# Startup reordered with biases spread by DMA, new PSUM rooms for the first two steps, and retuned tail of the GRU kernel

A Trainium2 kernel in Tile, reviewed for correctness before it was run.

## The reference

~~~python
import numpy as np
import jax
import jax.numpy as jnp
def _softmax(x, axis=-1):
    return jax.nn.softmax(x, axis=axis)
def _gelu(x):
    return jax.nn.gelu(x, approximate=True)
def _silu(x):
    return jax.nn.silu(x)
def _sigmoid(x):
    return jax.nn.sigmoid(x)
def _layernorm(x, axis=-1, eps=1e-05):
    m = jnp.mean(x, axis=axis, keepdims=True)
    v = jnp.var(x, axis=axis, keepdims=True)
    return (x - m) / jnp.sqrt(v + eps)
def _scatter_add(tgt, idx, src, axis=0):
    return tgt.at[idx].add(src)
def _segment_sum(src, seg, n):
    return jax.ops.segment_sum(src, seg, n)
kernel_name = 'mk_cond_resid_d1_seqx_r2_fb1bed'
def setup_inputs(seed: int=0):
    np.random.seed(seed)
    _w = jnp.asarray
    def _rec_inputs():
        import jax
        import jax.numpy as jnp
        _rk = jax.random.key(seed)
        x = -0.000125 + 0.9999 * jax.random.normal(jax.random.fold_in(_rk, 1), (64, 128, 512), jnp.float32)
        _lenS = 128 - jax.random.randint(jax.random.fold_in(_rk, 7), (64,), 0, max(1, 128 // 4) + 1, jnp.int32)
        _lenS2 = 128 - jax.random.randint(jax.random.fold_in(_rk, 8), (64,), 0, max(1, 128 // 4) + 1, jnp.int32)
        cond_1024 = -0.00493535 + 1.00056 * jax.random.normal(jax.random.fold_in(_rk, 11), (64, 512), jnp.float32)
        return (x, cond_1024)
    x, cond_1024 = _rec_inputs()
    def _L0_cond_setup():
        import jax, jax.numpy as jnp
        import numpy as np
        INPUT_DIM = 512
        HIDDEN_DIM = 512
        CHUNK_SIZE = 4
        def _linear_params(key, fan_in, fan_out):
            kw, kb = jax.random.split(key)
            bound = 1.0 / np.sqrt(fan_in)
            W = jax.random.uniform(kw, (fan_in, fan_out), jnp.float32, -bound, bound)
            b = jax.random.uniform(kb, (fan_out,), jnp.float32, -bound, bound)
            return (W, b)
        def _gru_forward(x, h0, Wz, bz, Wr, br, Wh, bh, Wp, bp):
            B, T, D = x.shape
            t = jnp.arange(T)
            do_prop = ((t + 1) % CHUNK_SIZE == 0) & (t < T - 1)
            xs = jnp.transpose(x, (1, 0, 2))
            def step(h, inp):
                x_t, prop = inp
                comb = jnp.concatenate([x_t, h], axis=-1)
                z = jax.nn.sigmoid(comb @ Wz + bz)
                r = jax.nn.sigmoid(comb @ Wr + br)
                comb2 = jnp.concatenate([x_t, r * h], axis=-1)
                h_cand = jnp.tanh(comb2 @ Wh + bh)
                h_new = (1.0 - z) * h + z * h_cand
                h_next = jnp.where(prop, jnp.tanh(h_new @ Wp + bp), h_new)
                return (h_next, h_new)
            _, ys = jax.lax.scan(step, h0, (xs, do_prop))
            return jnp.transpose(ys, (1, 0, 2))
        key = jax.random.key(seed)
        ks = jax.random.split(key, 6)
        x = jax.random.normal(ks[0], (64, 256, INPUT_DIM), jnp.float32)
        h0 = jax.random.normal(ks[1], (64, HIDDEN_DIM), jnp.float32)
        Wz, bz = _linear_params(ks[2], INPUT_DIM + HIDDEN_DIM, HIDDEN_DIM)
        Wr, br = _linear_params(ks[3], INPUT_DIM + HIDDEN_DIM, HIDDEN_DIM)
        Wh, bh = _linear_params(ks[4], INPUT_DIM + HIDDEN_DIM, HIDDEN_DIM)
        Wp, bp = _linear_params(ks[5], HIDDEN_DIM, HIDDEN_DIM)
        return {'x': x, 'h0': h0, 'Wz': Wz, 'bz': bz, 'Wr': Wr, 'br': br, 'Wh': Wh, 'bh': bh, 'Wp': Wp, 'bp': bp}
    _L0_cond_all = _L0_cond_setup()
    _L0_cond_in = {k: v for k, v in _L0_cond_all.items() if k in ('Wz', 'bz', 'Wr', 'br', 'Wh', 'bh', 'Wp', 'bp')}
    del _L0_cond_all
    return {'x': x, 'cond_1024': cond_1024, 'L0_cond_Wz': _L0_cond_in['Wz'], 'L0_cond_bz': _L0_cond_in['bz'], 'L0_cond_Wr': _L0_cond_in['Wr'], 'L0_cond_br': _L0_cond_in['br'], 'L0_cond_Wh': _L0_cond_in['Wh'], 'L0_cond_bh': _L0_cond_in['bh'], 'L0_cond_Wp': _L0_cond_in['Wp'], 'L0_cond_bp': _L0_cond_in['bp']}
def reference(x, cond_1024, L0_cond_Wz, L0_cond_bz, L0_cond_Wr, L0_cond_br, L0_cond_Wh, L0_cond_bh, L0_cond_Wp, L0_cond_bp):
    import jax
    import jax.numpy as jnp
    def _L0_cond_ref(x, h0, Wz, bz, Wr, br, Wh, bh, Wp, bp):
        import jax, jax.numpy as jnp
        import numpy as np
        INPUT_DIM = 512
        HIDDEN_DIM = 512
        CHUNK_SIZE = 4
        def _linear_params(key, fan_in, fan_out):
            kw, kb = jax.random.split(key)
            bound = 1.0 / np.sqrt(fan_in)
            W = jax.random.uniform(kw, (fan_in, fan_out), jnp.float32, -bound, bound)
            b = jax.random.uniform(kb, (fan_out,), jnp.float32, -bound, bound)
            return (W, b)
        def _gru_forward(x, h0, Wz, bz, Wr, br, Wh, bh, Wp, bp):
            B, T, D = x.shape
            t = jnp.arange(T)
            do_prop = ((t + 1) % CHUNK_SIZE == 0) & (t < T - 1)
            xs = jnp.transpose(x, (1, 0, 2))
            def step(h, inp):
                x_t, prop = inp
                comb = jnp.concatenate([x_t, h], axis=-1)
                z = jax.nn.sigmoid(comb @ Wz + bz)
                r = jax.nn.sigmoid(comb @ Wr + br)
                comb2 = jnp.concatenate([x_t, r * h], axis=-1)
                h_cand = jnp.tanh(comb2 @ Wh + bh)
                h_new = (1.0 - z) * h + z * h_cand
                h_next = jnp.where(prop, jnp.tanh(h_new @ Wp + bp), h_new)
                return (h_next, h_new)
            _, ys = jax.lax.scan(step, h0, (xs, do_prop))
            return jnp.transpose(ys, (1, 0, 2))
        return _gru_forward(x, h0, Wz, bz, Wr, br, Wh, bh, Wp, bp)
    x = x + _L0_cond_ref(x, cond_1024, L0_cond_Wz, L0_cond_bz, L0_cond_Wr, L0_cond_br, L0_cond_Wh, L0_cond_bh, L0_cond_Wp, L0_cond_bp)
    return x
_drawn_inputs = setup_inputs
def setup_inputs(seed=0):
    import zlib
    import numpy as np
    out = dict(_drawn_inputs(seed))
    spreads = {}
    factors = {'L0_cond_bz': 28.431,
     'L0_cond_Wr': 23.515,
     'L0_cond_br': 64.0,
     'L0_cond_bh': 4.394,
     'L0_cond_bp': 7.723}
    for name, (base, spread) in spreads.items():
        noise = np.random.default_rng([zlib.crc32(name.encode()), seed]).standard_normal(out[name].shape)
        drawn = base * np.exp(spread * noise) if base else spread * noise
        out[name] = jnp.asarray(drawn.astype(out[name].dtype))
    for name, factor in factors.items():
        out[name] = (out[name] * factor).astype(out[name].dtype)
    return out
~~~

## The kernel before

This version passed the check below.

~~~python
from contextlib import ExitStack
import concourse.bass as bass
import concourse.tile as tile
from concourse import mybir
from concourse.bass import ts
from concourse.masks import make_identity
from concourse._compat import with_exitstack
F32 = mybir.dt.float32
BF16 = mybir.dt.bfloat16
U16 = mybir.dt.uint16
AF = mybir.ActivationFunctionType
ALU = mybir.AluOpType
PSUM = bass.MemoryType.PSUM
@with_exitstack
def kernel_body(
    ctx: ExitStack,
    tc: tile.TileContext,
    x: bass.AP,
    h0: bass.AP,
    Wz: bass.AP,
    bz: bass.AP,
    Wr: bass.AP,
    br: bass.AP,
    Wh: bass.AP,
    bh: bass.AP,
    Wp: bass.AP,
    bp: bass.AP,
    out: bass.AP,
):
    nc = tc.nc
    B, T, D = x.shape
    H = h0.shape[1]
    P = 128
    S = 2
    V = B // S
    NQ = P // V
    J = H // NQ
    C = 2
    K = D // P
    Q4 = 4
    CHUNK = 4
    FIRST = 2
    LAST = T // Q4 - 1
    R, Z, H_ = range(3)
    assert V * NQ == P and D == H and J == P and T % 8 == 0
    const = ctx.enter_context(tc.tile_pool(name="const", bufs=1))
    xrp = ctx.enter_context(tc.tile_pool(name="xr", bufs=2))
    one = ctx.enter_context(tc.tile_pool(name="one", bufs=1))
    xtp = ctx.enter_context(tc.tile_pool(name="xt", bufs=2))
    mbp = ctx.enter_context(tc.tile_pool(name="mb", bufs=3))
    two = ctx.enter_context(tc.tile_pool(name="two", bufs=2))
    ps_c = ctx.enter_context(tc.tile_pool(name="ps_c", bufs=1, space=PSUM))
    ctx.enter_context(tc.manual_schedule())
    zeros = one.tile([P, 4 * J], BF16, tag="cq", name="zeros")
    nc.vector.memset(zeros, 0.0)
    ones = const.tile([1, V], F32, name="ones")
    nc.gpsimd.memset(ones, 1.0)
    ident = const.tile([B, B], F32, name="ident")
    make_identity(nc, ident)
    wx = const.tile([P, K, 3, H], F32, name="wx")
    wh = [const.tile([P, K, H], F32, name=f"wh_{i}") for i in range(3)]
    wp = const.tile([P, K, H], F32, name="wp")
    tw_all = const.tile([P, 3, S * NQ * 3 * J // 2], F32, name="tw")
    tw = {
        n: tw_all[:, n - 2].rearrange("p (a q g u) -> p a q g u", a=S, q=NQ, g=3) for n in (2, 3, 4)
    }
    d5 = const.tile([P, S, NQ, 3, J // 2], F32, name="d5")
    din = const.tile([P, 3, NQ, 3, J // 4], F32, name="din")
    tt = const.tile([P, 7, 3, NQ, 3, J // 4], F32, name="tt")
    gates_in = (Wr, Wz, Wh)
    bias_row = tw_all.rearrange("p a b -> p (a b)")[0:1, : 3 * H].rearrange("p (i n) -> p i n", i=3)
    def part(q):
        return slice(q * V, (q + 1) * V)
    def load_x(tile_, t0, n, j=0, engs=(nc.sync, nc.sync)):
        for h in range(S):
            for q in (0, 2, 1, 3):
                engs[q // 2].dma_start(
                    out=tile_[part(q), j : j + n, h, :], in_=x[ts(h, V), t0 : t0 + n, ts(q, J)]
                )
    def load_w(wt, w, k0=0, k1=K, engs=(nc.sync, nc.sync)):
        for q in (0, 2, 1, 3):
            engs[q // 2].dma_start(
                out=wt[part(q), k0:k1, :],
                in_=w[q * P + k0 * V : q * P + k1 * V, :].rearrange("(k e) n -> e k n", e=V),
            )
    both_queues = (nc.sync, nc.scalar)
    xr = {}
    def new_xr(g):
        xr[g] = xrp.tile([P, Q4, S, J], F32, tag="xr", name=f"xr_{g}")
    def load_step(t, engs=both_queues):
        for q in (0, 2, 1, 3):
            engs[q // 2].dma_start(
                out=xr[0][part(q), t], in_=x[:, t, ts(q, J)].rearrange("(h b) u -> b h u", h=S)
            )
    def load_wx(i, k0, k1):
        nc.sync.dma_start(
            out=wx[:, k0:k1, i, :],
            in_=gates_in[i][:D].rearrange("(p k) n -> p k n", k=K)[:, k0:k1],
        )
    h_init = two.tile([P, S, J], F32, tag="h", name="h_init")
    bias_x = const.tile([P, C, S, 3, J // 2], F32, name="bias_x")
    bias_p = const.tile([P, S, J], F32, name="bias_p")
    new_xr(0)
    x_rows = one.tile([P, Q4, S, J], F32, tag="xs0", name="x_rows")[:B].rearrange(
        "b t h u -> b (t h u)"
    )
    for t in range(2):
        both_queues[t].dma_start(out=x_rows[:, ts(t, D)], in_=x[:, t, :])
    for k0 in (0, 2):
        load_wx(R, k0, k0 + 2)
    for i, b in enumerate((br, bh, bz)):
        nc.gpsimd.dma_start(out=bias_row[:, i, :], in_=b.rearrange("(o n) -> o n", o=1))
    dummy = const.tile([1, 1], F32, name="dummy")
    nc.scalar.activation(dummy, ones[:, 0:1], AF.Sigmoid)
    for i in (Z, H_):
        load_wx(i, 0, K)
    load_step(2, (nc.sync, nc.sync))
    held = const.tile([1, 1], F32, name="held")
    nc.gpsimd.tensor_copy(held, wx[0:1, 2, R, 0:1])
    for h in range(S):
        nc.gpsimd.dma_start(
            out=h_init[:, h, :],
            in_=h0[ts(h, V), :].rearrange("b (q j) -> q b j", q=NQ),
        )
    def load_wh(i):
        load_w(wh[i], gates_in[i][D:], engs=both_queues)
    xs = {}
    def load_xs(g):
        if g * Q4 < T:
            xs[g] = one.tile([P, Q4, S, J], F32, tag=f"xs{g % 2}", name=f"xs_{g}")
            load_x(xs[g], g * Q4, Q4)
    def later_loads():
        new_xr(1)
        load_x(xr[1], Q4, Q4)
        for t in range(2):
            for h in range(S):
                nc.sync.dma_start(
                    out=xr[0][:, t, h, :], in_=x[ts(h, V), t, :].rearrange("b (q u) -> q b u", q=NQ)
                )
        load_xs(2)
        load_w(wp, Wp)
        for q in range(NQ):
            nc.sync.dma_start(
                out=bias_p[part(q)],
                in_=bp.rearrange("(o d c j) -> c o d j", o=1, d=2, c=2)[q % 2].broadcast_to(
                    [V, S, J]
                ),
            )
    P_ = 3
    rec = [ps_c.tile([P, 2, 2, J], F32, name=f"rec_{n}") for n in ("0", "1", "z")]
    z = rec[2][:, 1]
    def gate_ps(i, h):
        return rec[2][:, 0] if i == Z else rec[h][:, 0 if i == R else 1]
    scratch = [ps_c.tile([P, 4 * J], F32, name=f"scratch_{n}") for n in "qraxy"]
    q_ps, r_ps, a_ps, *x_two = (
        s[:, : 3 * J].rearrange("p (m h v) -> p m h v", m=2, h=S) for s in scratch
    )
    q_bank, r_bank, a_bank, *x_banks = range(5)
    r_ = scratch[r_bank][:, 3 * J :]
    def quarters(v):
        return v.rearrange("p n (d c j) -> p c n d j", d=2, c=2)
    def spread(bank, rows, which):
        bank = bank.rearrange("p (i d j) -> p i d j", i=2, d=2)
        for h in range(S):
            for c in range(2):
                nc.tensor.matmul(
                    bank[part(2 * h + c), 0 : len(which)],
                    lhsT=ones,
                    rhs=quarters(bias_row[:, rows])[:, c],
                    start=True,
                    stop=True,
                )
        for j, i in enumerate(which):
            nc.scalar.copy(
                bias_x[:, :, :, i, :].rearrange("p n d u -> p d n u"),
                bank[:, j].rearrange("p d (n u) -> p d n u", n=C),
            )
    bias0 = bias_x[:, 0]
    bias_d = const.tile([P, S, 3, J // 2], F32, name="bias_d")
    def idle(n):
        for i in range(n):
            nc.tensor.matmul(
                rec[i // NQ % 3].rearrange("p a d n -> p (a d n)")[part(i % NQ)],
                lhsT=zeros[:, :V],
                rhs=zeros,
                start=True,
                stop=True,
            )
    def products(ps, h, left, rhs, start=False):
        for c in range(2):
            nc.tensor.matmul(
                ps[part(2 * h + c)],
                lhsT=left,
                rhs=rhs(c),
                start=start,
                stop=True,
                skip_group_check=True,
            )
    def gate(i, h, lT, w):
        for k in range(K):
            products(gate_ps(i, h), h, lT[:, h, ts(k, V)], lambda c: quarters(w)[:, c, k])
            yield S * J
    def product(ps, h, lT, w, k, start=False):
        c0, s0 = divmod(k, C)
        products(
            ps.rearrange("p (d j) -> p d j", d=2),
            h,
            lT[:, c0, s0 * B + h * V : s0 * B + (h + 1) * V],
            lambda c: quarters(w)[:, c, k],
            start,
        )
    def crossed(dst, h, i, func):
        for d in range(2):
            nc.scalar.activation(dst[ts(d, 2 * V)], gate_ps(i, h)[ts(h, 2 * V), d, :], func)
    def turn(dst, src):
        nc.vector.transpose(out=dst, in_=src)
    def new_T(tag, name):
        return two.tile([P, S, P], F32, tag=tag, name=name)
    xT = {}
    def join_x(g, i):
        if g * Q4 >= T:
            return
        if g not in xT:
            xT[g] = xtp.tile([P, Q4, C, P], F32, tag="xT", name=f"xT_{g}")
        src = xr[g] if g < FIRST else xs[g]
        nc.vector.transpose(
            out=xT[g][:, i].rearrange("p c (a h b) -> p h (c a) b", a=S, h=S),
            in_=src[:, i].rearrange("p h (e k) -> p h k e", k=K),
        )
    def turn_rows(t, bank):
        if 0 not in xT:
            xT[0] = xtp.tile([P, Q4, C, P], F32, tag="xT", name="xT_0")
        for k in range(K):
            nc.tensor.transpose(
                bank[:, ts(k, B)],
                x_rows[:, ts(t, D)].rearrange("b (p k) -> b k p", k=K)[:, k],
                ident,
            )
        nc.vector.tensor_copy(xT[0][:, t].rearrange("p c n -> p (c n)"), bank[:, : K * B])
    def outer(kb, nb, ka):
        return wx[:, kb * S + ka, :, :].rearrange("p g (q n u) -> p n q g u", q=NQ, n=C)[:, nb]
    OPERAND = {
        1: lambda ka: outer(0, 0, ka),
        2: lambda ka: outer(1, 0, ka),
        3: lambda ka: outer(1, 1, ka),
        4: lambda ka: tw[4][:, ka],
        5: lambda ka: d5[:, ka],
        6: lambda ka: tw[2][:, ka],
        7: lambda ka: tw[3][:, ka],
    }
    def inner(i, ka, na):
        return OPERAND[i](ka)[:, :, :, ts(na, J // 4)]
    def leftover(i):
        return din[:, i - 1] if i <= 3 else inner(i, 0, 1)
    def factor(i, j):
        return {
            1: lambda: inner(i, 0, 0),
            2: lambda: inner(i, 1, 0),
            3: lambda: inner(i, 1, 1),
            4: lambda: tt[:, i - 1, 2],
            5: lambda: leftover(i),
            6: lambda: tt[:, i - 1, 0],
            7: lambda: tt[:, i - 1, 1],
        }[j]()
    def sum_outer(n):
        for ka in range(S):
            if n == 3:
                nc.gpsimd.tensor_sub(tw[3][:, ka], outer(1, 1, ka), outer(0, 1, ka))
            elif n == 2:
                nc.gpsimd.tensor_add(tw[2][:, ka], tw[3][:, ka], outer(0, 0, ka))
            else:
                nc.gpsimd.tensor_sub(tw[4][:, ka], outer(1, 0, ka), tw[2][:, ka])
    def sum_outer_1(eng):
        for ka in range(S):
            eng.tensor_sub(d5[:, ka], outer(0, 1, ka), outer(0, 0, ka))
    def sum_inner(i, eng, gates=slice(0, 3)):
        def of(v):
            return v[:, :, gates]
        t = [of(tt[:, i - 1, n]) for n in range(3)]
        v = {ab: of(inner(i, *ab)) for ab in ((0, 0), (0, 1), (1, 0), (1, 1))}
        eng.tensor_sub(t[1], v[1, 1], v[0, 1])
        eng.tensor_add(t[0], t[1], v[0, 0])
        eng.tensor_sub(t[2], v[1, 0], t[0])
        eng.tensor_sub(of(leftover(i)), v[0, 1], v[0, 0])
    sx = {}
    def four(dst, top, low):
        half = B
        left, right = (lambda v: v[..., :half]), (lambda v: v[..., half:])
        nc.gpsimd.tensor_add(dst[0], left(low), right(low))
        nc.gpsimd.tensor_sub(dst[1], dst[0], left(top))
        nc.gpsimd.tensor_sub(dst[2], left(top), left(low))
        nc.gpsimd.tensor_sub(dst[3], right(top), dst[1])
    def sum_raw12(g):
        v = xT[g]
        sx[g, 12] = one.tile([P, 4, C, B], F32, tag="s12r", name=f"s12r_{g}")
        four([sx[g, 12][:, n] for n in range(4)], v[:, 0], v[:, 1])
    def sum_raw34(g):
        v = xT[g]
        sx[g, 34] = one.tile([P, 4, C, B], F32, tag="s73", name=f"s34r_{g}")
        four([sx[g, 34][:, n] for n in range(4)], v[:, 2], v[:, 3])
    def sum_raw4(g):
        v = xT[g]
        sx[g, 4] = one.tile([P, 4, B], F32, tag="s4r", name=f"s4r_{g}")
        four([sx[g, 4][:, n] for n in range(4)], v[:, 2, 1], v[:, 3, 1])
    def sum_s12(g):
        v = xT[g]
        o = sx[g, "o12"] = one.tile([P, 2, 2, P], F32, tag="o12", name=f"o12_{g}")
        nc.gpsimd.tensor_add(o[:, 0], v[:, 2:4, 0, :], v[:, 2:4, 1, :])
        nc.gpsimd.tensor_sub(o[:, 1], o[:, 0], v[:, 0:2, 0, :])
        s = sx[g, 56] = one.tile([P, 4, 2, B], F32, tag="s56", name=f"s56_{g}")
        four([s[:, n] for n in range(4)], o[:, :, 0], o[:, :, 1])
    def sum_s34(g):
        v = xT[g]
        o = sx[g, "o34"] = one.tile([P, 2, 2, P], F32, tag="o34", name=f"o34_{g}")
        nc.gpsimd.tensor_sub(o[:, 0], v[:, 0:2, 0, :], v[:, 2:4, 0, :])
        nc.gpsimd.tensor_sub(o[:, 1], v[:, 0:2, 1, :], sx[g, "o12"][:, 1])
        s = sx[g, 73] = one.tile([P, 4, 2, B], F32, tag="s73", name=f"s73_{g}")
        four([s[:, n] for n in range(4)], o[:, :, 0], o[:, :, 1])
    def lhs(g, i, j):
        if i in (1, 2):
            rows, s = (xT[g][:, 0, i - 1], xT[g][:, 1, i - 1]), lambda n: sx[g, 12][:, n, i - 1]
        elif i in (8, 9):
            rows, s = (xT[g][:, 2, i - 8], xT[g][:, 3, i - 8]), lambda n: sx[g, 34][:, n, i - 8]
        elif i == 4:
            rows, s = (xT[g][:, 2, 1], xT[g][:, 3, 1]), lambda n: sx[g, 4][:, n]
        else:
            key, tab, n0 = {
                5: ("o12", 56, 0), 6: ("o12", 56, 1), 7: ("o34", 73, 0), 3: ("o34", 73, 1)
            }[i]
            o = sx[g, key][:, n0]
            rows, s = (o[:, 0], o[:, 1]), lambda n: sx[g, tab][:, n, n0]
        if j in (1, 2):
            return rows[0][:, ts(j - 1, B)]
        if j == 4:
            return rows[1][:, ts(1, B)]
        return s({5: 0, 6: 1, 7: 2, 3: 3}[j])
    cp = {}
    G = {}
    def new_cp(q):
        if q not in cp:
            cp[q] = one.tile([P, C, 2, S, 3, J // 2], F32, tag=f"cp{q % 2}", name=f"cp_{q}")
            for b in range(2):
                G[2 * q + b] = cp[q][:, :, b]
    def seed(i, t, h):
        if t < T:
            rows = slice(None) if i == Z else ts(h, 2 * V)
            nc.scalar.copy(
                gate_ps(i, h)[rows].rearrange("p d (c n) -> p d c n", c=C),
                G[t][rows, :, :, i, :].rearrange("p c d n -> p d c n"),
            )
    queue = []
    place = [0, 0]
    reader = {}
    def put(units):
        for unit, cols, bank, end, read in units:
            queue.append((unit, cols, reader.get(bank, -1), end))
            for b in read:
                reader[b] = len(queue) - 1
    def fill(n, h):
        for _ in range(n):
            if place[h] == len(queue):
                return
            unit, cols, after, end = queue[place[h]]
            while h == 0 and after >= place[1]:
                yield 0
            unit(h)
            yield cols
            place[h] += 1
            if h == 1 and end is not None:
                end()
    def banks(t):
        first, second = scratch[:2] if t % 2 == 0 else scratch[2:4]
        rooms = (first[:, : S * J], first[:, S * J :], second[:, : S * J])
        return (rooms[0], rooms[2], rooms[1]) if t == T - 1 else rooms
    def add_bias(t, gates):
        new_cp(t // 2)
        for i in gates:
            nc.vector.tensor_add(
                G[t][:, :, :, i, :],
                banks(t)[i].rearrange("p (h c n) -> p c h n", h=S, c=C),
                bias_x[:, :, :, i, :],
            )
    def plain_unit(t, e, k, start, end=None, gates=()):
        g, i = divmod(t, Q4)
        bank = (q_bank, q_bank, r_bank) if t % 2 == 0 else (a_bank, a_bank, x_banks[0])
        if t == T - 1:
            bank = (a_bank, x_banks[0], a_bank)
        second = H_ if t == T - 1 else Z
        return (
            lambda h: product(
                banks(t)[e], h, xT[g][:, i], wx[:, :, e, :], k, start and e != second
            ),
            S * J,
            bank[e],
            end,
            {bank[e] for e in gates},
        )
    def plain(t, gates=(R, Z, H_)):
        order = [(e, k) for e in gates for k in range(K)]
        if t == Q4 - 1:
            order = [(e, k) for k in range(K) for e in gates]
        return [
            plain_unit(
                t,
                e,
                k,
                k == 0,
                *((lambda: add_bias(t, gates), gates) if t > 1 and (e, k) == order[-1] else ()),
            )
            for e, k in order
        ]
    MB = {}
    TERMS = {8: ((8, 1),), 9: ((9, 2),), 10: ((1, 5), (2, 3)), 11: ((8, 5), (9, 3))}
    def terms(i):
        return TERMS.get(i, ((i, i),))
    def batch(n, ms):
        def runs(ps):
            return ps.rearrange("p m h (g u) -> p m (h g) u", g=3)
        def unit(h, ps, m, j, e, start):
            g, i = ms[m]
            x_, w_ = terms(i)[e]
            right = factor(w_, j)
            products(
                ps[:, m].rearrange("p d (g u) -> p d g u", g=3),
                h,
                lhs(g, x_, j)[:, ts(h, V)],
                lambda c: right[:, c::2],
                start and m == 0 and e == 0,
            )
        def units(ps, j, start):
            return [
                lambda h, m=m, e=e: unit(h, ps, m, j, e, start)
                for m, (_, i) in enumerate(ms)
                for e in range(len(terms(i)))
            ]
        nm = len(ms)
        what = f"{ms[0][0]}_{ms[0][1]}"
        def blocks(b, a):
            return MB[what][:, :nm, b].rearrange("p m h g (a u) -> p m a (h g) u", a=2)[:, :, a]
        def copied(tag, name, ps):
            c = one.tile([P, 2, S, 3 * J // 4], F32, tag=tag, name=f"{name}_{what}")
            nc.scalar.copy(c[:, :nm], ps[:, :nm])
            return c
        x_ps, x_bank = x_two[len(T2) % 2], x_banks[len(T2) % 2]
        T2[what] = q1 = q2 = None
        def end_x():
            MB[what] = mbp.tile([P, 2, 2, S, 3, J // 2], F32, tag="mb", name=f"mb_{what}")
            for m, (g, i) in enumerate(ms):
                M[g, i] = MB[what][:, m]
            T2[what] = copied("cx", "cx", x_ps)
        def end_q():
            nonlocal q1
            q1 = copied("cq", "cq", q_ps)
        def end_r():
            nc.vector.tensor_add(T2[what][:, :nm], r_ps[:, :nm], T2[what][:, :nm])
            nc.vector.tensor_add(blocks(0, 0), runs(a_ps[:, :nm]), runs(q1[:, :nm]))
        def end_q2():
            nonlocal q2
            q2 = copied("cq", "cq2", q_ps)
            nc.vector.tensor_add(blocks(1, 1), runs(q_ps[:, :nm]), runs(T2[what][:, :nm]))
        def end_r2():
            nc.vector.tensor_add(blocks(0, 1), runs(r_ps[:, :nm]), runs(q2[:, :nm]))
            nc.vector.tensor_add(blocks(1, 0), runs(x_ps[:, :nm]), runs(q2[:, :nm]))
        seq = []
        for ps, bank, j, start, end, read in (
            (a_ps, a_bank, 2, True, None, ()),
            (x_ps, x_bank, 7, True, end_x, (x_bank,)),
            (q_ps, q_bank, 1, True, end_q, (q_bank,)),
            (r_ps, r_bank, 5, True, end_r, (r_bank, a_bank)),
            (x_ps, x_bank, 4, False, None, ()),
            (q_ps, q_bank, 6, False, end_q2, (q_bank,)),
            (r_ps, r_bank, 3, False, end_r2, (r_bank, x_bank)),
        ):
            us = units(ps, j, start)
            seq += [(u, 3 * J // 2, bank, None, ()) for u in us[:-1]]
            seq.append((us[-1], 3 * J // 2, bank, end, read))
        return seq
    M = {}
    T2 = {}
    def batches(g):
        if g * Q4 >= T:
            return []
        ms = [(g, i) for i in (1, 2, 6, 5, 7, 3, 4)]
        if g + 1 < LAST:
            ms += [(g + 1, i) for i in (1, 6, 2, 5, 3, 7, 4)]
        else:
            ms.pop()
        return sum((batch((g, n), ms[2 * n : 2 * n + 2]) for n in range(7) if 2 * n < len(ms)), [])
    def flat(v):
        return v.rearrange("p b h g u -> p (b h g u)")
    def add(dst, a, b):
        nc.gpsimd.tensor_add(dst, a, b)
    def with_bias(g, i, v):
        m = M[g, i].rearrange("p b d g u -> p b (d g u)")
        v = v.rearrange("p d g u -> p (d g u)")
        nc.gpsimd.tensor_add(m, m, v.unsqueeze(1).to_broadcast([P, 2, 3 * J]))
    def c_block(g, a, nb):
        new_cp(2 * g + a)
        return flat(cp[2 * g + a][:, nb])
    def m_(g, i):
        return flat(M[g, i])
    def outer_1(g):
        with_bias(g, 1, bias0)
    def outer_c11(g):
        add(c_block(g, 0, 0), m_(g, 1), m_(g, 2))
    def outer_u1(g):
        add(m_(g, 6), m_(g, 6), m_(g, 1))
    def outer_5(g):
        with_bias(g, 5, bias_d)
        add(c_block(g, 0, 1), m_(g, 6), m_(g, 5))
    def outer_c12(g):
        add(c_block(g, 0, 1), c_block(g, 0, 1), m_(g, 3))
    def outer_u2(g):
        add(m_(g, 7), m_(g, 7), m_(g, 6))
    def outer_c22(g):
        add(c_block(g, 1, 1), m_(g, 7), m_(g, 5))
    def outer_c21(g):
        add(c_block(g, 1, 0), m_(g, 7), m_(g, 4))
    def pair_left(a, p1, p2, g=1):
        with_bias(g, p2, bias0)
        add(c_block(g, a, 0), m_(g, p1), m_(g, p2))
    def pair_right(a, p1, x_, g=1):
        with_bias(g, x_, bias_x[:, 1])
        add(c_block(g, a, 1), m_(g, p1), m_(g, x_))
    PLACES = (
        (1, 7, 6), (1, 7, 0), (6, 8, 0), (6, 8, 0), (1, 8, 5), (1, 7, 0), (6, 8, 0), (6, 6, 0),
    )
    HEAD = {0: (4, 6, 0), 1: (8, 6, 0), 2: (16, 12, 0), 3: (8, 6, 8), 4: (6, 8, 0)}
    TAIL = {
        T - 10: (6, 8, 0), T - 9: (1, 7, 5), T - 8: (1, 7, 0), T - 7: (1, 5, 0), T - 6: (0, 5, 0),
        T - 5: (0, 4, 3), T - 4: (0, 5, 0), T - 3: (0, 4, 0), T - 2: (0, 4, 0), T - 1: (0, 0, 0),
    }
    def both(n):
        for _ in range(n):
            for h in range(S):
                for _ in fill(1, h):
                    pass
    def now(units):
        put(units)
        both(len(units))
    first = {i: [plain(t, (i,)) for t in range(2)] for i in (R, Z, H_)}
    idle(24)
    turn_rows(0, scratch[4])
    idle(8)
    turn_rows(1, scratch[3])
    idle(12)
    for half_k in (slice(0, 2), slice(2, K)):
        for t in range(2):
            now(first[R][t][half_k])
    spread(scratch[3], slice(0, 2), (R, H_))
    load_wh(R)
    load_step(3, (nc.sync, nc.sync))
    now(first[Z][0])
    for i in (1, 2):
        sum_inner(i, nc.vector, slice(0, 2))
    now(first[Z][1])
    for t in range(2):
        add_bias(t, (R,))
    for h in range(S):
        seed(R, 0, h)
    spread(scratch[4], slice(2, 3), (Z,))
    nc.gpsimd.tensor_sub(bias_d, bias_x[:, 1], bias0)
    load_wh(Z)
    for t in range(2):
        add_bias(t, (Z,))
    seed(Z, 0, 0)
    load_wh(H_)
    join_x(0, 2)
    hT = new_T("hT", "hT_init")
    for h in range(S):
        turn(hT[:, h, :], h_init[:, h, :])
    for i in (1, 2):
        sum_inner(i, nc.vector, slice(2, 3))
    now(sum(first[H_], []))
    for t in range(2):
        add_bias(t, (H_,))
    join_x(0, 3)
    sum_outer_1(nc.vector)
    nc.gpsimd.tensor_copy(held, d5[0:1, 1, 0, 0, 0:1])
    for i in (3, 5):
        sum_inner(i, nc.gpsimd)
    sum_outer(3)
    later_loads()
    put(plain(2, (R, Z)) + plain(3) + plain(2, (H_,)))
    both(9)
    state = {0: (h_init, hT)}
    def late(t):
        return t == T - 7 or t >= T - 5
    made = {}
    def shared(t, name, new):
        if (t, name) not in made:
            made[t, name] = new()
        return made[t, name]
    def new_two(name, t):
        return shared(t, name, lambda: two.tile([P, S, J], F32, tag=name, name=f"{name}_{t}"))
    def new_turned(tag, name, t):
        return shared(t, name, lambda: new_T(tag, f"{name}_{t}"))
    def begin(t):
        u = (t - 3) % 8
        even = FIRST + 2 * ((t - 3) // 8)
        if t == 1:
            put(batch((1, 0), [(1, 1), (1, 2)]))
        elif t == 2:
            put(batch((1, 1), [(1, 10), (1, 11)]) + batch((1, 2), [(1, 8), (1, 9)]))
        elif t == 3:
            put(batches(FIRST))
        elif u == 7:
            put(batches(even + 2))
        if t == T - 10:
            put(
                batch((LAST, 0), [(LAST - 1, 4), (LAST, 1)])
                + batch((LAST, 1), [(LAST, 2), (LAST, 10)])
                + plain(T - 1, (R,))[:2]
                + plain(T - 2)
                + plain(T - 1, (R,))[2:]
                + plain(T - 1, (Z,))
                + plain(T - 1, (H_,))
            )
    def behind_r(t, duo, u):
        odd = FIRST + 2 * duo + 1
        if t == 2:
            pair_left(0, 1, 2)
            sum_inner(7, nc.gpsimd)
        elif t == 3:
            pair_right(0, 1, 10)
        if t == 4:
            sum_inner(4, nc.gpsimd)
        if u == 0 and duo >= 1 and odd - 2 < LAST:
            outer_u2(odd - 2)
    def join(t, duo, u, n):
        even, odd = FIRST + 2 * duo, FIRST + 2 * duo + 1
        if t == 1:
            join_x(1, 2 + n)
        elif t == 2:
            join_x(2, n)
        elif t == 4:
            join_x(3, 2 * n)
            join_x(3, 2 * n + 1)
        elif n == 0:
            if duo >= 0 and u in (5, 6):
                join_x(even + 2, u - 5)
            elif duo >= 0 and u == 7:
                join_x(even + 2, 2)
                join_x(even + 2, 3)
            elif duo >= 1 and u == 1:
                join_x(odd, 0)
                join_x(odd, 1)
            elif duo >= 1 and u in (2, 3):
                join_x(odd, u)
    def behind_step(t, duo, u, h_new):
        g, j = divmod(t, Q4)
        even, odd = FIRST + 2 * duo, FIRST + 2 * duo + 1
        if t == T - 7:
            pair_left(0, 1, 2, LAST)
            pair_right(0, 1, 10, LAST)
        if t == 0:
            join_x(1, 0)
            join_x(1, 1)
            sum_raw12(1)
            sum_outer(2)
            sum_outer(4)
        if t == 3:
            pair_left(1, 8, 9)
            pair_right(1, 8, 11)
        if duo >= 0:
            if u == 0 and duo >= 1 and odd - 2 < LAST:
                outer_c22(odd - 2)
                outer_c21(odd - 2)
            if even * Q4 < T:
                if u == 0:
                    sum_s34(even)
                elif u == 1:
                    outer_1(even)
                    outer_c11(even)
                    sum_raw12(odd)
                elif u == 2:
                    outer_u1(even)
                    outer_5(even)
                    sum_raw4(even)
                elif u == 3:
                    outer_c12(even)
                    outer_u2(even)
                    outer_c22(even)
                    if odd < LAST:
                        sum_s12(odd)
                elif u == 4:
                    if odd < LAST:
                        sum_s34(odd)
                    outer_c21(even)
                    if odd < LAST:
                        outer_1(odd)
                elif u == 5 and odd < LAST:
                    sum_raw4(odd)
                elif u == 6 and odd < LAST:
                    outer_u1(odd)
                    outer_c11(odd)
                elif u == 7 and odd < LAST:
                    outer_5(odd)
                    outer_c12(odd)
        if duo >= -1 and (even + 2) * Q4 < T:
            if t == 2 or (u == 6 and duo >= 0):
                sum_raw12(even + 2)
            if u == 7:
                sum_s12(even + 2)
        if t < T - 1:
            nc.gpsimd.tensor_add(xr[g][:, j], xr[g][:, j], h_new)
        n = 0
        if t >= T - CHUNK:
            n = 3 if t == T - 2 else 0
        elif j == Q4 - 1:
            n = 4
        if n:
            for h in range(S):
                for q in range(NQ):
                    nc.sync.dma_start(
                        out=out[ts(h, V), t - n + 1 : t + 1, ts(q, J)],
                        in_=xr[g][part(q), j - n + 1 : j + 1, h, :],
                    )
        if j == 1 and g >= 1 and (g + 1) * Q4 < T:
            new_xr(g + 1)
            load_x(xr[g + 1], (g + 1) * Q4, Q4)
        if t in (1, 2):
            load_xs(t + 2)
        if duo >= 0:
            if u == 3:
                load_xs(odd + 2)
            elif u == 7:
                load_xs(even + 4)
    def half(h):
        for t in range(T):
            g, j = divmod(t, Q4)
            prop = j == CHUNK - 1 and t < T - 1
            last = t == T - 1
            duo, u = divmod(t - 3, 8)
            places = HEAD.get(t) or TAIL.get(t) or PLACES[u]
            if h == 0:
                begin(t)
            h_old, hT = state[t]
            yield from gate(R, h, hT, wh[R])
            if h == 1:
                behind_r(t, duo, u)
            rh, rhT = new_two("rh", t), new_turned("rhT", "rhT", t)
            crossed(r_, h, R, AF.Sigmoid)
            nc.vector.tensor_mul(rh[:, h, :], r_, h_old[:, h, :])
            turn(rhT[:, h, :], rh[:, h, :])
            if late(t) or t == 0:
                seed(H_, t, h)
            if t not in (3, T - 5):
                seed(R, t + 1, h)
            if h == 1:
                join(t, duo, u, 0)
            if t == 0:
                yield from fill(2 * K - 3, h)
            yield from gate(Z, h, hT, wh[Z])
            keep = new_two("keep", t)
            z_ = z
            if late(t):
                z_ = shared(t, "z", lambda: one.tile([P, S, J], F32, tag="o12", name=f"z_{t}"))
            def gate_z(part, halves, h_old=h_old, z_=z_, keep=keep):
                for i in halves:
                    crossed(z_[:, i, :], i, Z, AF.Sigmoid)
                nc.vector.scalar_tensor_tensor(
                    out=keep[:, part, :],
                    in0=z_[:, part, :],
                    scalar=1.0,
                    in1=h_old[:, part, :],
                    op0=ALU.subtract,
                    op1=ALU.mult,
                )
                if last:
                    o = xr[g][:, j, part, :]
                    nc.gpsimd.tensor_sub(o, o, keep[:, part, :])
            if h == 1:
                if late(t):
                    gate_z(0, (0,))
                    if last:
                        gate_z(1, (1,))
                else:
                    gate_z(slice(0, S), range(S))
                join(t, duo, u, 1)
                if t == 1:
                    sum_raw34(1)
                    sum_inner(6, nc.gpsimd)
                if t == 2:
                    for n in range(2, 4):
                        join_x(2, n)
            yield from fill(places[0], h)
            yield from gate(H_, h, rhT, wh[H_])
            h_new = new_two("h", t)
            cand = new_two("c", t)
            if late(t) and h == 1 and not last:
                gate_z(1, (1,))
            crossed(cand[:, h, :], h, H_, AF.Tanh)
            c = z_[:, h, :]
            nc.vector.tensor_mul(c, cand[:, h, :], c)
            if last:
                o = xr[g][:, j, h, :]
                nc.vector.tensor_add(o, c, o)
                (nc.sync, nc.scalar)[h].dma_start(
                    out=out[ts(h, V), t, :].rearrange("b (q n) -> q b n", q=NQ), in_=o
                )
                return
            hT = new_turned("hT", "hT", t)
            nc.vector.tensor_sub(h_new[:, h, :], c, keep[:, h, :])
            turn(hT[:, h, :], h_new[:, h, :])
            if prop:
                nc.scalar.copy(gate_ps(P_, h)[ts(h, 2 * V)], bias_p[ts(h, 2 * V)])
            elif not late(t + 1):
                seed(H_, t + 1, h)
            if h == 1:
                seed(Z, t + 1, 0)
            state[t + 1] = h_new, hT
            yield from fill(places[1], h)
            if prop:
                yield from gate(P_, h, hT, wp)
                h_next = new_two("hprop", t)
                hT = new_turned("hT", "hpT", t)
                crossed(h_next[:, h, :], h, P_, AF.Tanh)
                turn(hT[:, h, :], h_next[:, h, :])
                if t in (3, T - 5):
                    seed(R, t + 1, h)
                if not late(t + 1):
                    seed(H_, t + 1, h)
                state[t + 1] = h_next, hT
                yield from fill(places[2], h)
            if h == 1:
                behind_step(t, duo, u, h_new)
    LAG = 700
    halves = [half(0), half(1)]
    at = [0, LAG]
    live = [True, True]
    while any(live):
        h = 0 if live[0] and (not live[1] or at[0] <= at[1]) else 1
        cost = next(halves[h], None)
        if cost is None:
            live[h] = False
        elif cost == 0:
            at[1] += next(halves[1], 0)
        else:
            at[h] += cost
_INS = [
    "x",
    "cond_1024",
    "L0_cond_Wz",
    "L0_cond_bz",
    "L0_cond_Wr",
    "L0_cond_br",
    "L0_cond_Wh",
    "L0_cond_bh",
    "L0_cond_Wp",
    "L0_cond_bp",
]
_OUTS = [((64, 128, 512), "float32")]
def kernel(**inputs):
    import numpy as _np
    import concourse.bacc as _bacc
    import concourse.tile as _tile
    from concourse import mybir as _mybir
    from concourse.bass_utils import run_bass_kernel_spmd as _run
    nc = _bacc.Bacc("TRN2", target_bir_lowering=False, num_devices=1)
    arrays, args = {}, []
    for name in _INS:
        a = _np.ascontiguousarray(inputs[name])
        arrays[f"in_{name}_dram"] = a
        args.append(nc.dram_tensor(f"in_{name}_dram", a.shape, _mybir.dt.from_np(a.dtype), kind="ExternalInput").ap())
    for i, (shape, dtype) in enumerate(_OUTS):
        dt = _mybir.dt.from_np(_np.dtype(dtype))
        args.append(nc.dram_tensor(f"out_{i}_dram", shape, dt, kind="ExternalOutput").ap())
    with _tile.TileContext(nc) as tc:
        kernel_body(tc, *args)
    r = _run(nc, [arrays], core_ids=[0])
    got = tuple(r.results[0][f"out_{i}_dram"] for i in range(len(_OUTS)))
    return got[0]
~~~

## The change

The change shortens the head and tail of a 128-step GRU kernel. Biases now arrive already spread over the four partition groups by broadcast DMAs into a corner of `tw_all`, so the `ones` matmuls and the `spread` helper go away. Weight loads are cut finer and reordered so that the input products of steps 0 and 1 start earlier, with R, Z and H each given its own PSUM room. Near the end, a few filler matmuls move between steps, one subtraction moves to VectorE and the last store is split over two queues.

~~~diff
--- before.py
+++ after.py
@@ -52,10 +52,8 @@
     ps_c = ctx.enter_context(tc.tile_pool(name="ps_c", bufs=1, space=PSUM))
     ctx.enter_context(tc.manual_schedule())
     zeros = one.tile([P, 4 * J], BF16, tag="cq", name="zeros")
     nc.vector.memset(zeros, 0.0)
-    ones = const.tile([1, V], F32, name="ones")
-    nc.gpsimd.memset(ones, 1.0)
     ident = const.tile([B, B], F32, name="ident")
     make_identity(nc, ident)
     wx = const.tile([P, K, 3, H], F32, name="wx")
     wh = [const.tile([P, K, H], F32, name=f"wh_{i}") for i in range(3)]
@@ -67,9 +65,11 @@
     d5 = const.tile([P, S, NQ, 3, J // 2], F32, name="d5")
     din = const.tile([P, 3, NQ, 3, J // 4], F32, name="din")
     tt = const.tile([P, 7, 3, NQ, 3, J // 4], F32, name="tt")
     gates_in = (Wr, Wz, Wh)
-    bias_row = tw_all.rearrange("p a b -> p (a b)")[0:1, : 3 * H].rearrange("p (i n) -> p i n", i=3)
+    bias_in = tw_all.rearrange("p a b -> p (a b)")[:, : 3 * S * J].rearrange(
+        "p (i d j) -> p i d j", i=3, d=S
+    )
     def part(q):
         return slice(q * V, (q + 1) * V)
     def load_x(tile_, t0, n, j=0, engs=(nc.sync, nc.sync)):
         for h in range(S):
@@ -91,10 +91,10 @@
         for q in (0, 2, 1, 3):
             engs[q // 2].dma_start(
                 out=xr[0][part(q), t], in_=x[:, t, ts(q, J)].rearrange("(h b) u -> b h u", h=S)
             )
-    def load_wx(i, k0, k1):
-        nc.sync.dma_start(
+    def load_wx(i, k0, k1, eng=nc.sync):
+        eng.dma_start(
             out=wx[:, k0:k1, i, :],
             in_=gates_in[i][:D].rearrange("(p k) n -> p k n", k=K)[:, k0:k1],
         )
     h_init = two.tile([P, S, J], F32, tag="h", name="h_init")
@@ -103,41 +103,50 @@
     new_xr(0)
     x_rows = one.tile([P, Q4, S, J], F32, tag="xs0", name="x_rows")[:B].rearrange(
         "b t h u -> b (t h u)"
     )
-    for t in range(2):
-        both_queues[t].dma_start(out=x_rows[:, ts(t, D)], in_=x[:, t, :])
-    for k0 in (0, 2):
-        load_wx(R, k0, k0 + 2)
-    for i, b in enumerate((br, bh, bz)):
-        nc.gpsimd.dma_start(out=bias_row[:, i, :], in_=b.rearrange("(o n) -> o n", o=1))
+    def load_rows(t, eng):
+        eng.dma_start(out=x_rows[:, ts(t, D)], in_=x[:, t, :])
+    load_rows(0, nc.sync)
+    load_wx(R, 0, 1, nc.scalar)
+    load_rows(1, nc.scalar)
+    for k in range(1, K):
+        load_wx(R, k, k + 1)
+    for k in (0, 2):
+        load_wx(Z, k, k + 2)
     dummy = const.tile([1, 1], F32, name="dummy")
-    nc.scalar.activation(dummy, ones[:, 0:1], AF.Sigmoid)
-    for i in (Z, H_):
-        load_wx(i, 0, K)
+    nc.scalar.activation(dummy, zeros[0:1, 0:1], AF.Sigmoid)
     load_step(2, (nc.sync, nc.sync))
+    for k in (0, 2):
+        load_wx(H_, k, k + 2)
     held = const.tile([1, 1], F32, name="held")
-    nc.gpsimd.tensor_copy(held, wx[0:1, 2, R, 0:1])
+    nc.gpsimd.tensor_copy(held, wx[0:1, 0, Z, 0:1])
+    def load_bias(i, b):
+        for q in range(NQ):
+            nc.gpsimd.dma_start(
+                out=bias_in[part(q), i],
+                in_=b.rearrange("(o d c j) -> c o d j", o=1, d=2, c=2)[q % 2].broadcast_to(
+                    [V, S, J]
+                ),
+            )
+    load_bias(R, br)
     for h in range(S):
         nc.gpsimd.dma_start(
             out=h_init[:, h, :],
             in_=h0[ts(h, V), :].rearrange("b (q j) -> q b j", q=NQ),
         )
+    load_bias(Z, bz)
+    load_bias(H_, bh)
     def load_wh(i):
-        load_w(wh[i], gates_in[i][D:], engs=both_queues)
+        load_w(wh[i], gates_in[i][D:])
     xs = {}
     def load_xs(g):
         if g * Q4 < T:
             xs[g] = one.tile([P, Q4, S, J], F32, tag=f"xs{g % 2}", name=f"xs_{g}")
             load_x(xs[g], g * Q4, Q4)
     def later_loads():
         new_xr(1)
         load_x(xr[1], Q4, Q4)
-        for t in range(2):
-            for h in range(S):
-                nc.sync.dma_start(
-                    out=xr[0][:, t, h, :], in_=x[ts(h, V), t, :].rearrange("b (q u) -> q b u", q=NQ)
-                )
         load_xs(2)
         load_w(wp, Wp)
         for q in range(NQ):
             nc.sync.dma_start(
@@ -158,24 +167,13 @@
     q_bank, r_bank, a_bank, *x_banks = range(5)
     r_ = scratch[r_bank][:, 3 * J :]
     def quarters(v):
         return v.rearrange("p n (d c j) -> p c n d j", d=2, c=2)
-    def spread(bank, rows, which):
-        bank = bank.rearrange("p (i d j) -> p i d j", i=2, d=2)
-        for h in range(S):
-            for c in range(2):
-                nc.tensor.matmul(
-                    bank[part(2 * h + c), 0 : len(which)],
-                    lhsT=ones,
-                    rhs=quarters(bias_row[:, rows])[:, c],
-                    start=True,
-                    stop=True,
-                )
-        for j, i in enumerate(which):
-            nc.scalar.copy(
-                bias_x[:, :, :, i, :].rearrange("p n d u -> p d n u"),
-                bank[:, j].rearrange("p d (n u) -> p d n u", n=C),
-            )
+    def place_bias(i):
+        nc.scalar.copy(
+            bias_x[:, :, :, i, :].rearrange("p n d u -> p d n u"),
+            bias_in[:, i].rearrange("p d (n u) -> p d n u", n=C),
+        )
     bias0 = bias_x[:, 0]
     bias_d = const.tile([P, S, 3, J // 2], F32, name="bias_d")
     def idle(n):
         for i in range(n):
@@ -369,8 +367,10 @@
             if h == 1 and end is not None:
                 end()
     def banks(t):
         first, second = scratch[:2] if t % 2 == 0 else scratch[2:4]
+        if t < 2:
+            return first[:, : S * J], second[:, : S * J], scratch[4][:, ts(t, S * J)]
         rooms = (first[:, : S * J], first[:, S * J :], second[:, : S * J])
         return (rooms[0], rooms[2], rooms[1]) if t == T - 1 else rooms
     def add_bias(t, gates):
         new_cp(t // 2)
@@ -384,9 +384,9 @@
         g, i = divmod(t, Q4)
         bank = (q_bank, q_bank, r_bank) if t % 2 == 0 else (a_bank, a_bank, x_banks[0])
         if t == T - 1:
             bank = (a_bank, x_banks[0], a_bank)
-        second = H_ if t == T - 1 else Z
+        second = H_ if t in (1, T - 1) else None if t == 0 else Z
         return (
             lambda h: product(
                 banks(t)[e], h, xT[g][:, i], wx[:, :, e, :], k, start and e != second
             ),
@@ -526,10 +526,10 @@
         (1, 7, 6), (1, 7, 0), (6, 8, 0), (6, 8, 0), (1, 8, 5), (1, 7, 0), (6, 8, 0), (6, 6, 0),
     )
     HEAD = {0: (4, 6, 0), 1: (8, 6, 0), 2: (16, 12, 0), 3: (8, 6, 8), 4: (6, 8, 0)}
     TAIL = {
-        T - 10: (6, 8, 0), T - 9: (1, 7, 5), T - 8: (1, 7, 0), T - 7: (1, 5, 0), T - 6: (0, 5, 0),
-        T - 5: (0, 4, 3), T - 4: (0, 5, 0), T - 3: (0, 4, 0), T - 2: (0, 4, 0), T - 1: (0, 0, 0),
+        T - 10: (6, 8, 0), T - 9: (1, 7, 5), T - 8: (1, 7, 0), T - 7: (0, 6, 0), T - 6: (0, 5, 0),
+        T - 5: (0, 4, 3), T - 4: (0, 4, 0), T - 3: (0, 4, 0), T - 2: (0, 5, 0), T - 1: (0, 0, 0),
     }
     def both(n):
         for _ in range(n):
             for h in range(S):
@@ -540,50 +540,54 @@
         both(len(units))
     first = {i: [plain(t, (i,)) for t in range(2)] for i in (R, Z, H_)}
     idle(24)
     turn_rows(0, scratch[4])
-    idle(8)
+    idle(4)
+    now(first[R][0][:1])
     turn_rows(1, scratch[3])
-    idle(12)
+    for t, k in ((0, 1), (1, 0), (1, 1), (0, 2), (1, 2), (0, 3), (1, 3)):
+        now([first[R][t][k]])
     for half_k in (slice(0, 2), slice(2, K)):
         for t in range(2):
-            now(first[R][t][half_k])
-    spread(scratch[3], slice(0, 2), (R, H_))
+            now(first[Z][t][half_k])
     load_wh(R)
     load_step(3, (nc.sync, nc.sync))
-    now(first[Z][0])
-    for i in (1, 2):
-        sum_inner(i, nc.vector, slice(0, 2))
-    now(first[Z][1])
+    load_x(xr[0], 0, 2)
+    load_wh(Z)
+    load_wh(H_)
+    sum_inner(1, nc.vector, slice(0, 2))
+    join_x(0, 2)
+    place_bias(R)
     for t in range(2):
         add_bias(t, (R,))
     for h in range(S):
         seed(R, 0, h)
-    spread(scratch[4], slice(2, 3), (Z,))
-    nc.gpsimd.tensor_sub(bias_d, bias_x[:, 1], bias0)
-    load_wh(Z)
+    sum_inner(2, nc.vector, slice(0, 2))
+    place_bias(Z)
     for t in range(2):
         add_bias(t, (Z,))
     seed(Z, 0, 0)
-    load_wh(H_)
-    join_x(0, 2)
     hT = new_T("hT", "hT_init")
     for h in range(S):
         turn(hT[:, h, :], h_init[:, h, :])
+    for half_k in (slice(0, 2), slice(2, K)):
+        for t in range(2):
+            now(first[H_][t][half_k])
+    sum_outer_1(nc.vector)
+    join_x(0, 3)
+    place_bias(H_)
+    for t in range(2):
+        add_bias(t, (H_,))
     for i in (1, 2):
         sum_inner(i, nc.vector, slice(2, 3))
-    now(sum(first[H_], []))
-    for t in range(2):
-        add_bias(t, (H_,))
-    join_x(0, 3)
-    sum_outer_1(nc.vector)
+    nc.gpsimd.tensor_sub(bias_d, bias_x[:, 1], bias0)
     nc.gpsimd.tensor_copy(held, d5[0:1, 1, 0, 0, 0:1])
     for i in (3, 5):
         sum_inner(i, nc.gpsimd)
     sum_outer(3)
     later_loads()
     put(plain(2, (R, Z)) + plain(3) + plain(2, (H_,)))
-    both(9)
+    both(8)
     state = {0: (h_init, hT)}
     def late(t):
         return t == T - 7 or t >= T - 5
     made = {}
@@ -749,9 +753,9 @@
                 seed(R, t + 1, h)
             if h == 1:
                 join(t, duo, u, 0)
             if t == 0:
-                yield from fill(2 * K - 3, h)
+                yield from fill(2 * K - 2, h)
             yield from gate(Z, h, hT, wh[Z])
             keep = new_two("keep", t)
             z_ = z
             if late(t):
@@ -768,9 +772,9 @@
                     op1=ALU.mult,
                 )
                 if last:
                     o = xr[g][:, j, part, :]
-                    nc.gpsimd.tensor_sub(o, o, keep[:, part, :])
+                    nc.vector.tensor_sub(o, o, keep[:, part, :])
             if h == 1:
                 if late(t):
                     gate_z(0, (0,))
                     if last:
@@ -795,11 +799,15 @@
             nc.vector.tensor_mul(c, cand[:, h, :], c)
             if last:
                 o = xr[g][:, j, h, :]
                 nc.vector.tensor_add(o, c, o)
-                (nc.sync, nc.scalar)[h].dma_start(
-                    out=out[ts(h, V), t, :].rearrange("b (q n) -> q b n", q=NQ), in_=o
-                )
+                if h == 0:
+                    nc.sync.dma_start(
+                        out=out[ts(h, V), t, :].rearrange("b (q n) -> q b n", q=NQ), in_=o
+                    )
+                else:
+                    for q in (0, 2, 1, 3):
+                        both_queues[q // 2].dma_start(out=out[ts(h, V), t, ts(q, J)], in_=o[part(q)])
                 return
             hT = new_turned("hT", "hT", t)
             nc.vector.tensor_sub(h_new[:, h, :], c, keep[:, h, :])
             turn(hT[:, h, :], h_new[:, h, :])
~~~

## The check

The check is the build for the chip, then a run in the instruction-level simulator with its race detector on. The run must end, and the outputs must be finite and agree with the reference within bounds. The ways it can end:

A. it passes
B. a data race: two accesses to the same memory (SBUF, PSUM or DRAM) that nothing orders, a PSUM bank conflict among them
C. a semaphore race: a wait that different increments can meet, or an increment or clear that is not ordered with a wait and can change what the wait sees
D. deadlock or hang: instructions wait on each other for ever, whether the build finds the cycle, the simulator stops, or the run times out
E. NaN or inf turns up in an output or on the way
F. wrong values: finite, but they differ from the reference by more than the check allows
G. a read of memory that was never written or still holds another tile's data, or an access out of bounds
H. the build refuses the kernel: no space, an operand or instruction that the hardware rules do not allow, or a check of the builder such as low-precision accumulation
I. the chip stops the program with an error

## The review, before the run

**PSUM rooms for t < 2 (most at risk).** The new rooms for t=0 are R in `scratch[0][:, :256]`, Z in `scratch[1][:, :256]` and H in `scratch[4][:, 0:256]`. For t=1 they are `scratch[2]`, `scratch[3]` and `scratch[4][:, 256:512]`.
- Only the two H groups share a bank. `second = H_ if t in (1, T - 1) else None if t == 0 else Z` gives t=0 a start on every gate and denies it to H at t=1.
- The H loop issues t=0 k=0,1, then t=1 k=0,1, then both k=2,3. Each unit runs for h=0 and h=1, so all four quadrants are started by t=0 k=0 before t=1 writes.
- The Trainium skill's PSUM page says a start clears the whole 2 KiB bank on the quadrants written. So t=1 k=0 overwrites and nothing clears the bits afterwards.
- `turn_rows` uses `scratch[4]` and `scratch[3]` earlier. Z at t=1 and H at t=0 both start fresh, after the VectorE copies in program order.

**Stale bank labels.** `plain_unit` still labels t<2 units with the old banks. Those units have `gates=()`, so they record no reader and `after` is -1. `both` therefore cannot spin. Every `add_bias` for t<2 is emitted before `put(plain(2, ...))` reuses the banks.

**Each product exactly once.** R is `[:1]` of t=0, then the list (0,1),(1,0),(1,1),(0,2),(1,2),(0,3),(1,3). That is four k per step, in order. Z and H go by halves. `plain(2)` and `plain(3)` keep R's start ahead of Z in the shared bank.

**rec bits.** `idle(24)` alone covers three banks by four quadrants twice. The bits that the ScalarE seeds rely on are set even with fewer later idles.

**Bias path.** `bias_in` is `tw_all[:, 0, :768]`, which is `tw[2][:, 0]`.
- Its first other writer is `sum_outer(2)` in `behind_step` at t=0, after all three `place_bias` calls. `sum_outer(3)` writes only `tw[3]`.
- The DMA gives part(q) the values `b[d, q % 2, j]`, as the old matmul did, and has the form already used for `bias_p`.
- `bias_d` is computed after `place_bias(H_)`.

**Loads.** `load_x(xr[0], 0, 2)` replaces the removed loop in `later_loads` with the same layout, and `load_step` covers 2 and 3. `ones` and `bias_row` have no remaining use. `zeros` is written before `dummy` reads it.

**Queue counts, head.** Nine units up front and five at t=0 become eight and six (`2 * K - 2`). With (4,6,0), t=0 consumes exactly the 16 units left.

**Queue counts, tail.** At T-10 there are 6 left plus 14+21+24 = 59 put, so 65.
- The new places leave 51, 38, 30, 24, 19, 12, 8, 4 and 0 after T-10 to T-2.
- The batch for `pair_left`/`pair_right` ends when 24 are left, at T-7 as before and ahead of `behind_step`.
- Step 126 ends in T-4 and its R seed is in T-3. R of 127 ends in T-4, Z in T-3 and H in T-2.
- The seed of H at T-1 is the tightest. Half 0 reaches it 1024 columns after its T-2 filler; half 1 finishes that filler 700 columns later by the same clock. `add_bias` is therefore emitted first.
- At T-7, dropping the single filler before H leaves half 0 1024 columns from Z to its use of z. Half 1 emits `gate_z` at 700. T-6 already ran that way.

**Engine order.** ScalarE waits for bias DMAs, which sit behind `held`, which waits only for a sync-queue weight load. VectorE and PE wait on earlier work. No cycle appears.

**Last step.** `tensor_sub` on VectorE uses the same operands, and Tile orders it with the following add. The four stores for h=1 cover disjoint 32×128 blocks with the right q and b mapping.

The least trusted place is the shared `scratch[4]` bank with its unstarted H group at t=1. The issue order above closes it.

A 93%, B 1%, C 1%, D 1%, E 0.5%, F 1.5%, G 1%, H 0.5%, I 0.5%.

Forecast: A

## The result

The version passed the check.

## An earlier try

An earlier version of this change read memory that it had not written, or went out of bounds:

~~~text
RuntimeError: Attempt to read data for sbuf tensor mb_1_1_658 (id: 43) accessed memory that's partially uninitialized
~~~

From that version to this one:

~~~diff
--- before.py
+++ after.py
@@ -754,7 +754,7 @@
             if h == 1:
                 join(t, duo, u, 0)
             if t == 0:
-                yield from fill(2 * K - 3, h)
+                yield from fill(2 * K - 2, h)
             yield from gate(Z, h, hT, wh[Z])
             keep = new_two("keep", t)
             z_ = z
~~~

## Which parts matter

Each of these was run through the same check:

- the change without its part at lines 753 to 801 (from `yield from fill(2 * K - 3, h)`) of the kernel before: read memory that it had not written, or went out of bounds ("RuntimeError: Attempt to read data for sbuf tensor mb_1_1_658 (id: 43) accessed memory that's partially uninitialized")

## Why

**The head queue count is what the runs decide.** `put(plain(2, (R, Z)) + plain(3) + plain(2, (H_,)))` queues 8 + 12 + 4 = 24 units, and `both(8)` leaves 16. At t=0 each half runs `fill(2 * K - 2, h)`, which is 6, then 4 and 6 from `HEAD`. That is 16, so the queue is empty when t=1 begins.

The slack is zero. `begin(1)` puts `batch((1, 0), [(1, 1), (1, 2)])`, which is 7 products of 2 units, or 14. `HEAD[1]` is (8, 6, 0), also 14. The last of those units triggers `end_r2`, which writes blocks (0, 1) and (1, 0) of `mb_1_1`.

At t=2, half 1 calls `behind_r` after its R gate and before its next filler. There `pair_left(0, 1, 2)` adds bias to all of `M[1, 2]` and reads `M[1, 1]`.

The earlier try kept `2 * K - 3` beside `both(8)`: 5 + 4 + 6 = 15, one unit short. That unit moves into t=1, and the last unit of the batch moves into t=2, behind `pair_left`. The read of `mb_1_1` is then emitted before half of the tile is written, as the tool reported: "accessed memory that's partially uninitialized". Tile orders accesses as they are emitted and cannot supply a write that comes later. The kernel before balanced as well: `both(9)` left 15 for 5 + 4 + 6.

The change without its part at lines 753 to 801 also goes back to 5 and fails with the same message. That run does not judge the moved `tensor_sub` or the split store. The message names the tile and not the reader; `pair_left` follows from the code.

**The shared H bank.** H of steps 0 and 1 sits in the two halves of `scratch[4]`. `second = H_ if t in (1, T - 1) else None if t == 0 else Z` lets t=0 start and t=1 not. The loop issues t=0 with k=0 and 1, for both halves and so all four quadrants, before t=1 writes.

With the old `second`, H of t=1 would start while t=0 still had k=2 and 3 to add. It would clear the bits, and t=0 would lose its first two partial products. Z of t=1 would also add onto the x rows that `turn_rows` left in `scratch[3]`, wherever their bits are still set. Neither was run.

**Bias storage.** `bias_in` covers the first 768 floats of `tw_all`, which are `tw[2][:, 0]`. `sum_outer(2)` overwrites them only in `behind_step` at t=0, after every `place_bias`. Moving both `sum_outer(3)` and `sum_outer(2)` to right ahead of `place_bias(H_)` would put weight sums into the bias; not run.

**Tail counts.** 6 + 59 = 65 units stand at T-10. The new places leave 51, 38, 30, 24, 19, 12, 8, 4 and 0. The 24 left after T-7 are exactly the plain units, so the last batch ends before `pair_left(0, 1, 2, LAST)`. Filler for H of the final step ends in T-2; half 1 finishes it 700 columns behind half 0, which has a 1024-column R gate before `seed(H_, t, h)`.

Apart from the group at 753 to 801, no run separates the parts. The pass shows that the whole holds, not how much margin the tail has.

## On a chip

The pass does not show that the reordered head or the new tail is faster, nor how far the hardware's activation results move the values over 128 recurrent steps. For both points, no chip run is shown.

## The review in hindsight

The forecast was right, and the deciding step was "With (4,6,0), t=0 consumes exactly the 16 units left." It tied the new `both(8)` to the new `2 * K - 2`, which the earlier try and the partial run show to be the pair that must move together.

The ranking was off. The review named `scratch[4]` as the least trusted place, yet the slip that failed when run was one unit in the head count. It also stopped at the end of t=0: it did not go on to the 14 units of `batch((1, 0), ...)` against the 14 of `HEAD[1]`, nor to `pair_left` at t=2, which shows why "exactly" is required.

One comparison could be closer. For T-7 the review says "T-6 already ran that way", but `late(T - 6)` is false, so T-6 takes the other `gate_z` branch. The column counts at T-6 are the same, but T-5 and T-4 are late and already had 0 in first place, so they are the closer precedents. The 700 against 1024 argument stands without it.

## What to carry to other kernels

When work is dealt out from a queue by fixed counts, recount the supply and every withdrawal up to the first consumer that assumes the work is done; one unit moved out of a prologue must be taken up elsewhere. Automatic dependency tracking does not help when a read is emitted before its write. When PSUM rooms move, recheck which group starts each bank: by the Trainium skill's page "PSUM — Partial Sum Buffer", a start clears the bits of the whole bank on the quadrants it writes.
